# A change to a kernel

A Trainium2 kernel in raw Bass. Each change is traced through the code before it is run; then its result is given, and at the end why.

## The inputs

From the reference program:

~~~python
kernel_name = 'mk_macaron_d1_jaxref_r8_d6e7a3'
_drawn_inputs = setup_inputs
def setup_inputs(seed: int=0):
    np.random.seed(seed)
    _w = jnp.asarray
    def _L0_attn_setup():
        import jax, jax.numpy as jnp
        import numpy as np
        C = 128
        H = 16
        K = 2
        B, N = (4, 512)
        def _heads(t):
            shp = t.shape
            d = shp[-1] // H
            t = t.reshape(shp[:-1] + (H, d))
            return jnp.swapaxes(t, -2, -3)
        key = jax.random.key(seed)
        ks_ = jax.random.split(key, 12)
        s = 1.0 / np.sqrt(C)
        inp = {'x': jax.random.normal(ks_[0], (B, N, C), dtype=jnp.float32), 'Wq': jax.random.normal(ks_[1], (C, C), dtype=jnp.float32) * s, 'bq': jnp.zeros((C,), dtype=jnp.float32), 'Wk': jax.random.normal(ks_[2], (K, C, C), dtype=jnp.float32) * s, 'bk': jnp.zeros((K, C), dtype=jnp.float32), 'Wv': jax.random.normal(ks_[3], (K, C, C), dtype=jnp.float32) * s, 'bv': jnp.zeros((K, C), dtype=jnp.float32), 'Wo': jax.random.normal(ks_[4], (C, C), dtype=jnp.float32) * s, 'bo': jnp.zeros((C,), dtype=jnp.float32), 'ln_g': jnp.ones((C,), dtype=jnp.float32), 'ln_b': jnp.zeros((C,), dtype=jnp.float32)}
        return inp
    _L0_attn_in = _L0_attn_setup()
    def _L0_ffn_setup():
        import jax, jax.numpy as jnp
        import numpy as np
        B, T, DIM = (2, 256, 128)
        H, DH, E, K = (16, 64, 8, 2)
        key = jax.random.key(seed)
        ks = jax.random.split(key, 7)
        s = 0.02
        return {'x': jax.random.normal(ks[0], (B, T, DIM), jnp.float32), 'Wq': jax.random.normal(ks[1], (H, DH, DIM), jnp.float32) * s, 'Wk': jax.random.normal(ks[2], (H, DH, DIM), jnp.float32) * s, 'Wv': jax.random.normal(ks[3], (E, DH, DIM), jnp.float32) * s, 'Ws': jax.random.normal(ks[4], (H, E, DIM), jnp.float32) * s, 'Wd': jax.random.normal(ks[5], (H, E, DIM), jnp.float32) * s, 'Wo': jax.random.normal(ks[6], (E, DIM, DH), jnp.float32) * s}
    _L0_ffn_in = _L0_ffn_setup()
    _d = {'L0_attn_x': _L0_attn_in['x'], 'L0_attn_Wq': _L0_attn_in['Wq'], 'L0_attn_bq': _L0_attn_in['bq'], 'L0_attn_Wk': _L0_attn_in['Wk'], 'L0_attn_bk': _L0_attn_in['bk'], 'L0_attn_Wv': _L0_attn_in['Wv'], 'L0_attn_bv': _L0_attn_in['bv'], 'L0_attn_Wo': _L0_attn_in['Wo'], 'L0_attn_bo': _L0_attn_in['bo'], 'L0_attn_ln_g': _L0_attn_in['ln_g'], 'L0_attn_ln_b': _L0_attn_in['ln_b'], 'L0_ffn_Wq': _L0_ffn_in['Wq'], 'L0_ffn_Wk': _L0_ffn_in['Wk'], 'L0_ffn_Wv': _L0_ffn_in['Wv'], 'L0_ffn_Ws': _L0_ffn_in['Ws'], 'L0_ffn_Wd': _L0_ffn_in['Wd'], 'L0_ffn_Wo': _L0_ffn_in['Wo']}
    _x0 = _d['L0_attn_x']
    _d['L0_attn_x'] = jax.random.normal(jax.random.fold_in(jax.random.key(seed), 1), (32, 256, 128), dtype=_x0.dtype)
    del _x0
    return _d
def setup_inputs(seed=0):
    import zlib
    import numpy as np
    out = dict(_drawn_inputs(seed))
    spreads = {'L0_attn_bq': (0.0, 0.1),
     'L0_attn_bk': (0.0, 0.614),
     'L0_attn_bv': (0.0, 0.597),
     'L0_attn_bo': (0.0, 0.1),
     'L0_attn_ln_g': (1.0, 0.2),
     'L0_attn_ln_b': (0.0, 0.1)}
    factors = {'L0_ffn_Wq': 8.0,
     'L0_ffn_Wk': 8.0,
     'L0_ffn_Wv': 4.11,
     'L0_ffn_Ws': 5.856,
     'L0_ffn_Wd': 6.32,
     'L0_ffn_Wo': 4.148}
    for name, (base, spread) in spreads.items():
        noise = np.random.default_rng([zlib.crc32(name.encode()), seed]).standard_normal(out[name].shape)
        drawn = base * np.exp(spread * noise) if base else spread * noise
        out[name] = jnp.asarray(drawn.astype(out[name].dtype))
    for name, factor in factors.items():
        out[name] = (out[name] * factor).astype(out[name].dtype)
    return out
~~~

## The kernel

This version passes the check below. Parts that the changes do not touch are left out, as marked.

~~~python
from contextlib import ExitStack
import concourse.bass as bass
from concourse import mybir
F32 = mybir.dt.float32
F32R = mybir.dt.float32r
ALU = mybir.AluOpType
ACT = mybir.ActivationFunctionType
AX_X = mybir.AxisListType.X
P = 128
TK = 16
# ... lines 11 to 17 stand in the diff
    NSEQ, T, C = x.shape
    NT = T // P
    E, DH = WoT.shape[1], WoT.shape[0]
    H = WqT.shape[1] // DH
    HP = H // 2
    NG = T // TK
    NP = 2 * NG
    G2 = 2 * E
    HR = P // G2
# ... lines 27 to 35 stand in the diff
    assert NSEQ > LEAD
    order = [(s, True) for s in range(LEAD)]
    for s in range(NSEQ):
        order.append((s, False))
        if s + LEAD < NSEQ:
            order.append((s + LEAD, True))
    NPASS = len(order)
    total = NPASS * H
    attend_at = {k + 2: s for k, (s, first) in enumerate(order) if first}
    ctx = ExitStack()
    with ctx:
        def sb(name, shape, dtype=F32):
            return ctx.enter_context(nc.sbuf_tensor(name, shape, dtype))
# ... lines 49 to 57 left out
        wq = sb("wq", [P, 2, H * DH], F32R)
        wk = sb("wk", [P, 2, H * DH], F32R)
        wv = sb("wv", [P, 2, E * DH], F32R)
        wg = sb("wg", [P, 2, H * G2], F32R)
        wo = sb("wo", [P, E, C])
# ... lines 63 to 70 left out
        X = sb("X", [P, XRING, NT, C])
        XN = sb("XN", [P, 2, NT, C])
        XNT = sb("XNT", [P, T])
        XQ = sb("XQ", [P, 2, 2, T], F32R)
        XK = sb("XK", [P, 2, 2, T], F32R)
        STAT = sb("STAT", [P, 3, NT, 6])
# ... lines 77 to 86 stand in the diff
        GM = sb("GM", [P, NP, 2, E])
        MAXV = sb("MAXV", [P, NP * 2])
        MAXR = sb("MAXR", [P, NP * 2])
        SG = sb("SG", [P, NP, E])
        MIX = sb("MIX", [P, 2, NG, E])
        MASK = sb("MASK", [P, 3, NP, E])
        PJ_GE = sb("PJ_GE", [DH + 2 * G2, T, E])
        PJ = PJ_GE[0:DH, :, :]
        GE = PJ_GE[DH:DH + 2 * G2, :, :]
        PR = sb("PR", [P, NG, DH])
        BLK = sb("BLK", [P, 2, QG * 2, TK * E])
        MT = sb("MT", [P, 2, NC, QG * HP])
        BT = sb("BT", [P, 2, 2, QG, P])
        VT = sb("VT", [P, T, HP])
        V = sb("V", [P, 2, NT, HP, P])
        PB = sb("PB", [P, 3, NT, T])
        PT = sb("PT", [P, 4, NT, T])
        NMAX = sb("NMAX", [P, 4, NT])
        SUM = sb("SUM", [P, 2, NT, 2, HP])
        SUMT = sb("SUMT", [P, NT, 2, P])
# ... lines 107 to 113 stand in the diff
        AQ = sb("AQ", [P, T])
        AO = sb("AO", [P, NT, C])
        AON = sb("AON", [P, NT, C])
        AOT = sb("AOT", [P, T])
        psS = [pb(f"psS{i}", [P, NT, T]) for i in range(2)]
        psT = [pb(f"psT{i}", [P, NT, T]) for i in range(2)]
        psO = pb("psO", [P, T])
        psM = [pb(f"psM{i}", [P, 512]) for i in range(MISC)]
        raw_q = VT[:, 0:P, :].rearrange("p t h -> p (t h)")
        raw_k = VT[:, P:T, :].rearrange("p t h -> p (t h)")
        raw_g = V[:, 1, 0, 4:6, :].rearrange("p h d -> p (h d)")
        raw_v = V[:, 1, 0, 0:4, :].rearrange("p h d -> p (h d)")
        def sem(name):
            return ctx.enter_context(nc.semaphore(name))
        s_const = sem("s_const")
# ... lines 129 to 136 stand in the diff
        s_max = sem("s_max")
        s_exp = sem("s_exp")
        s_turn = sem("s_turn")
        s_pt = sem("s_pt")
        s_pv = sem("s_pv")
        s_at = sem("s_at")
        s_whi = sem("s_whi")
        s_wlo = sem("s_wlo")
        s_resid = sem("s_resid")
        s_power = sem("s_power")
# ... lines 147 to 150 left out
        s_qkhi = sem("s_qkhi")
        s_sig = sem("s_sig")
        s_pick = sem("s_pick")
        s_mask = sem("s_mask")
        s_mix = sem("s_mix")
        s_mt = sem("s_mt")
        s_bt = sem("s_bt")
        s_sumt = sem("s_sumt")
        s_masked = sem("s_masked")
        s_blk = sem("s_blk")
        s_s0 = sem("s_s0")
        s_bo = sem("s_bo")
# ... lines 163 to 170 stand in the diff
            turn = [0]
            uses = [0] * MISC
            frees = [0] * MISC
            def bank(key, parts=1):
# ... lines 175 to 183 left out
            def full(ins, key):
                ins.then_inc(s_fill[filled[key][0]], 1)
            def split_terms(M, j, w, i, x2):
                columns = slice(i * P, (i + 1) * P)
                dst = M[:, j * T:(j + 1) * T]
                eng.matmul(dst, w[:, 0, columns], x2[:, 0, :], start=True, stop=False)
                eng.matmul(dst, w[:, 0, columns], x2[:, 1, :], start=False, stop=False)
                return eng.matmul(dst, w[:, 1, columns], x2[:, 0, :], start=False, stop=True)
            def turn_x(p):
                eng.wait_ge(s_norm[0], p + 1)
                for key, turner in (("xq", ident), ("xk", keyorder)):
                    M = bank((key, p))
                    for n in range(NT):
                        ins = eng.transpose(M[:, n * P:(n + 1) * P], XN[:, 0, n, :], turner[:, :])
                    full(ins, (key, p))
            def gates(p):
                eng.wait_ge(*drained["xq", p])
                M = bank(("ge", p), 2)
                for r in range(R):
                    ins = split_terms(M, r, wg, r, XQ[:, p % 2, :, :])
                full(ins, ("ge", p))
            def values_project(p, i):
                eng.wait_ge(*drained["xk", p])
                M = bank(("pj", p, i), 2)
                for j in range(2):
                    ins = split_terms(M, j, wv, 2 * i + j, XK[:, p % 2, :, :])
                full(ins, ("pj", p, i))
# ... lines 211 to 220 left out
            def turn_gates(p):
                eng.wait_ge(*drained["ge", p])
                M = bank(("gs", p))
                for g in range(NG):
                    src = GE[:, g * TK:(g + 1) * TK, :].rearrange("p t h -> p (t h)")
                    ins = eng.transpose(M[:, g * 2 * G2:(g + 1) * 2 * G2], src, ident[DH:DH + 2 * G2, DH:DH + 2 * G2])
                full(ins, ("gs", p))
            def mix_values(p, c):
# ... lines 229 to 238 left out
            def turn_mixed(p, i):
                jt, hp0 = i // 2, 4 * (i % 2)
                for c in range(NC if i == 0 else 0):
                    eng.wait_ge(*drained["vt", p, c])
                M = bank(("v", p, i))
# ... lines 244 to 272 stand in the diff
                if n >= 2:
                    eng.wait_ge(s_pt, n - 1)
                for it in range(NT):
# ... lines 276 to 299 left out
            def turn_attended(p, c):
# ... lines 301 to 303 left out
                for j in range(QG):
                    src = AT[:, p % 2, (c * QG + j) * TK:(c * QG + j + 1) * TK, :].rearrange("p t h -> p (t h)")
                    ins = eng.transpose(M[:, j * P:(j + 1) * P], src, ident[:, :])
                full(ins, ("an", p, c))
            def spread(p, c):
                eng.wait_ge(*drained["an", p, c])
                eng.wait_ge(s_blk, NC * p + c + 1)
# ... lines 311 to 315 left out
                full(ins, ("ot", p, c))
            def combine(p, n):
                for c in range(NC if n == 0 else 0):
# ... lines 319 to 325 stand in the diff
                M = bank(("axt", s))
                for n in range(NT):
                    ins = eng.transpose(M[:, n * P:(n + 1) * P], XN[:, 1, n, :], ident[:, :])
                full(ins, ("axt", s))
            def attend_kv(s, n):
                if s == n == 0:
                    eng.wait_ge(s_resid, 5)
                eng.wait_ge(*drained["axt", s])
# ... lines 334 to 360 left out
            def attend_out(s):
                eng.wait_ge(*drained["aot", s])
                M = bank(("ay", s))
                for n in range(NT):
# ... lines 365 to 429 stand in the diff
                b, value = filled[key]
                eng.wait_ge(s_fill[b], value)
                return psM[b]
            def give(ins, key):
                ins.then_inc(drained[key][0], 1)
            def exponentials(n):
                p, h = divmod(n, H)
                r, o, par, hp = n % 4, p % 2, h % 2, h // 2
# ... lines 438 to 446 left out
            def keep_probs(n):
                eng.wait_ge(s_turn, n + 1)
                if n >= 4 and n % 2 == 0:
                    eng.wait_ge(s_pv, n // 2 - 1)
                eng.activation(PT[:, n % 4, :, :], psT[n % 2][:, :, :], ACT.Copy).then_inc(s_pt, 1)
            def split_x(p):
# ... lines 453 to 460 stand in the diff
                if p >= 1:
                    b, value = filled["gs", p - 1]
                    eng.wait_ge(s_fill[b], value)
# ... lines 464 to 467 left out
            def keep_projected(p, i):
# ... lines 469 to 474 left out
            def keep_turned_values(p, i):
                half = NG // 2
# ... lines 477 to 489 left out
            def keep_mixed(p, c):
                M = take(("vt", p, c))
                if c == 0 and p >= 1:
                    b, value = filled["v", p - 1, 3]
                    eng.wait_ge(s_fill[b], value)
                give(eng.activation(VT[:, c * QG * TK:(c + 1) * QG * TK, :], M[:, :].rearrange("p (t h) -> p t h", h=HP), ACT.Copy),
                     ("vt", p, c))
            def keep_turned_mixed(p, i):
                jt, hp0 = i // 2, 4 * (i % 2)
                M = take(("v", p, i))
# ... lines 500 to 512 stand in the diff
                    b, value = filled[("ot", p, c - 2) if c >= 2 else ("ot", p - 1, c + 2)]
                    eng.wait_ge(s_fill[b], value)
                give(eng.activation(AN[:, c % 2, :, :], M[:, :].rearrange("p (j t) -> p j t", j=QG), ACT.Copy), ("an", p, c))
            def keep_spread(p, c):
                M = take(("ot", p, c))
                if c == 0 and p >= 1:
# ... lines 519 to 525 stand in the diff
                if s >= 1:
                    b, value = filled["aq", s - 1]
                    eng.wait_ge(s_fill[b], value)
                give(eng.activation(XNT[:, :], M[:, 0:T], ACT.Copy), ("axt", s))
            def keep_attend_product(s):
                M = take(("ao", s))
                if s >= 1:
                    eng.wait_ge(s_norm[2], s)
                give(eng.activation(AO[:, :, :], M[:, 0:NT * C].rearrange("p (n c) -> p n c", n=NT), ACT.Copy), ("ao", s))
            eng.dma_start(keyorder[:], order_d).then_inc(s_const, 16)
# ... lines 536 to 579 stand in the diff
            stats = [0, 0, 0]
            def take(key):
                b, value = filled[key]
                eng.wait_ge(s_fill[b], value)
                return psM[b]
            def give(ins, key):
                ins.then_inc(drained[key][0], 1)
            def picked(ins):
                ins.then_inc(s_pick, 1)
                picks[0] += 1
                eng.wait_ge(s_pick, picks[0])
# ... lines 591 to 609 left out
            def norm_finish(q):
                s, _ = order[q]
                if q >= 1:
                    b, value = filled["xk", q - 1]
                    eng.wait_ge(s_fill[b], value)
                normalise(0, q, lambda n: X[:, s % XRING, n, :], lambda n: XN[:, 0, n, :])
# ... lines 616 to 618 left out
            def split_x(p):
                for i, (key, XD) in enumerate((("xq", XQ), ("xk", XK))):
                    b, _ = filled[key, p]
                    eng.wait_ge(s_xhi, 2 * p + i + 1)
                    give(eng.tensor_tensor(XD[:, p % 2, 1, :], psM[b][:, 0:T], XD[:, p % 2, 0, :].bitcast(F32), ALU.subtract), (key, p))
            def keep_gates(p):
                M = take(("ge", p))
                if p >= 1:
                    b, value = filled["gs", p - 1]
                    eng.wait_ge(s_fill[b], value)
# ... lines 629 to 632 left out
            def keep_projected(p, i):
                M = take(("pj", p, i))
                if i == 0 and p >= 1:
                    b, value = filled["pr", p - 1, 1]
# ... lines 637 to 692 stand in the diff
                if p >= 2:
                    eng.wait_ge(s_pv, HP * (p - 1))
                give(eng.tensor_copy(V[:, p % 2, jt, hp0:hp0 + 4, :], M[:, :].rearrange("p (j t) -> p j t", j=4)), ("v", p, i))
            def keep_product(n):
                p, h = divmod(n, H)
                eng.wait_ge(s_pv, n // 2 + 1)
                if h == 0 and p >= 2:
                    b, value = filled["an", p - 2, NC - 1]
                    eng.wait_ge(s_fill[b], value)
# ... lines 702 to 722 left out
            def keep_attended(p, c):
                M = take(("an", p, c))
                if c >= 2 or p >= 1:
                    b, value = filled[("ot", p, c - 2) if c >= 2 else ("ot", p - 1, c + 2)]
                    eng.wait_ge(s_fill[b], value)
                give(eng.tensor_copy(AN[:, c % 2, :, :], M[:, :].rearrange("p (j t) -> p j t", j=QG)), ("an", p, c))
            def add_out(p, n):
                xs = X[:, order[p][0] % XRING, n, :]
                M = take(("out", p, n))
                give(eng.scalar_tensor_tensor(xs, M[:, 0:C], 0.5, xs, ALU.mult, ALU.add), ("out", p, n))
# ... lines 733 to 765 left out
            def attend_finish_back(s):
                if s >= 1:
                    b, value = filled["aot", s - 1]
                    eng.wait_ge(s_fill[b], value)
                normalise(2, s, lambda n: AO[:, n, :], lambda n: AON[:, n, :])
            def attend_gain(s):
                M = take(("aot", s))
                if s >= 1:
                    b, value = filled["ay", s - 1]
                    eng.wait_ge(s_fill[b], value)
                give(eng.tensor_scalar(AOT[:, :], M[:, 0:T], lng[:, 0:1], lnb[:, 0:1], ALU.mult, ALU.add), ("aot", s))
            def attend_add(s):
# ... lines 778 to 847 stand in the diff
                eng.wait_ge(s_stat[k], 4 * i + 4)
                if i >= 1:
                    eng.wait_ge(s_norm[k], i)
                eng.tensor_scalar(RSTD[:, k, :], MV[:, k, :, 1], EPS, None, ALU.add).then_inc(s_rstd[k], 1)
                eng.wait_ge(s_rstd[k], 2 * i + 1)
                eng.tensor_tensor(RSTD[:, k, :], RSTD[:, k, :], power[:, :], ALU.pow).then_inc(s_rstd[k], 1)
            def value_blocks(p, b):
# ... lines 855 to 861 left out
                for par in range(2):
                    dst = BT[:, b % 2, par, :, :].rearrange("p k (t h) -> p k t h", h=HP)
                    shares = MT[:, par, b, :].rearrange("p (k h) -> p k h", h=HP).unsqueeze(2).to_broadcast(shape)
                    eng.tensor_tensor(dst, shares, d4, ALU.mult).then_inc(s_bt, 1)
            def mask_blocks(p, c):
# ... lines 867 to 869 left out
                if c >= 2 or p >= 1:
                    f, value = filled[("ot", p, c - 2) if c >= 2 else ("ot", p - 1, c + 2)]
                    eng.wait_ge(s_fill[f], value)
                dst = BLK[:, c % 2, :, :].rearrange("p a (t e) -> p a t e", e=E)
                shares = MASK[:, p % 3, c * QG * 2:(c + 1) * QG * 2, :].unsqueeze(2).to_broadcast(shape)
                d4 = delta[:, :].rearrange("p (t e) -> p t e", e=E).unsqueeze(1).to_broadcast(shape)
                eng.tensor_tensor(dst, shares, d4, ALU.mult).then_inc(s_blk, 1)
            def attend_bias(s):
                eng.wait_ge(*drained["ay", s])
                xn = X[:, s % XRING, :, :]
# ... lines 880 to 919 stand in the diff
                eng.wait_ge(*drained["out", p, 1])
                eng.dma_start(out[s].rearrange("(n p) c -> p n c", p=P), X[:, s % XRING]).then_inc(s_out[s % XRING], 16)
            load_x(0)
            for dst, src in ((ident[:], ident_d), (raw_g, WgT), (raw_q, WqT)):
                eng.dma_start(dst, src).then_inc(s_const, 16)
            load_x(1)
            for dst, src in ((delta, delta_d), (token, token_d), (group, group_d), (ramp, ramp_d), (headmask, heads_d),
                             (awq, aWq), (awkv, aWkv), (awo, aWo)):
                eng.dma_start(dst[:], src).then_inc(s_late, 16)
            for half in range(2):
                eng.dma_start(wo[half * DH:(half + 1) * DH], WoT).then_inc(s_late, 16)
            for dst, src in ((bq, b_q), (lng, ln_g), (lnb, ln_b)):
# ... lines 932 to 946 stand in the diff
    import numpy as np
    import concourse.bacc as bacc
# ... lines 949 to 988 left out
~~~

## The check

Each version is built for the chip and then run in the instruction-level simulator with its race detector on. The run must end, and the outputs must be finite and agree with the reference within bounds. A version can fail by a data race, a semaphore race, a deadlock, NaN or inf, wrong values, a read of memory that it has not written, or a refusal by the build. The simulator fills memory that was never written with NaN and refuses most reads of bytes that still belong to an earlier tile. The race detector takes semaphore waits and drains, with what follows from them, as order. Queue order serves between TensorE's matmuls and transposes, except in the row-tile case below; on another engine it does not order a compute instruction's write after an earlier compute instruction's read, whatever the distance. It also counts as data races, when nothing orders them, two engines on one PSUM bank and 32-partition quadrant, reads included; two matmuls from different row tiles of one tiling mode into one bank and quadrant; and two Pool instructions in which different Q7 cores both read or both write the same 16 partitions, the cores being counted from each operand's start partition. A wait on an engine's compute instruction covers its earlier compute instructions. Most reads of SBUF or PSUM bytes last written under another tensor's name are refused, padding included.

## Change 1, to the kernel above

~~~diff
--- before.py
+++ after.py
@@ -11,7 +11,7 @@
 EPS = 1e-5
 MISC = 3
 XRING = 8
-LEAD = 4
+LEAD = 5
 LOWEST = -3.0e38
 def macaron_kernel(nc, x, WqT, WkT, WvT, WgT, WoT, aWq, aWkv, aWo, b_q, b_kv, b_o, ln_g, ln_b,
                    ident_d, order_d, delta_d, token_d, group_d, ramp_d, heads_d, out):
@@ -27,9 +27,8 @@
     R = H // HR
     QG = 4
     NC = NG // QG
-    CH = 2
-    NCH = HP // CH
-    QRING = 3
+    CG = 2
+    HG = 2 * CG
     QSCALE = float(DH) ** -0.5
     SSCALE = (1.0 / 512.0) ** 2
     assert C == P and 2 * DH == P and TK * HP == P and TK * E == P and T == 2 * P and H == 16
@@ -77,10 +76,8 @@
         MV = sb("MV", [P, 3, NT, 2])
         RSTD = sb("RSTD", [P, 3, NT])
         power = sb("power", [P, NT])
-        LO = sb("LO", [P, 2, CH, T], F32R)
-        QS = sb("QS", [P, QRING, CH, 2, T], F32R)
-        KS = sb("KS", [P, QRING, CH, 2, T], F32R)
-        KL = sb("KL", [P, QRING, CH, T], F32R)
+        HL = sb("HL", [P, CG, 4, T], F32R)
+        SK = sb("SK", [P, 2, CG, 2, 3, T], F32R)
         GS = sb("GS", [P, NP, 2, E])
         F1 = sb("F1", [P, NP, 2, E])
         FW = sb("FW", [P, NP, 2, E])
@@ -107,7 +104,7 @@
         RSUM = sb("RSUM", [P, NG, 2])
         AT = sb("AT", [P, 2, T, HP])
         AN = sb("AN", [P, 2, QG, P])
-        OT = sb("OT", [P, E, T])
+        OT = sb("OT", [P, T, E])
         KV = sb("KV", [P, NT, 4 * C])
         S0 = sb("S0", [P, C])
         ST = sb("ST", [P, C])
@@ -129,8 +126,8 @@
         s_late = sem("s_late")
         s_x = [sem(f"s_x{i}") for i in range(XRING)]
         s_out = [sem(f"s_out{i}") for i in range(XRING)]
-        s_qmove = [sem(f"s_qmove{i}") for i in range(2)]
-        s_kmove = [sem(f"s_kmove{i}") for i in range(2)]
+        s_move = [sem(f"s_move{i}") for i in range(2)]
+        s_zero = sem("s_zero")
         s_fill = [sem(f"s_fill{i}") for i in range(MISC)]
         s_free = [sem(f"s_free{i}") for i in range(MISC)]
         s_score = sem("s_score")
@@ -163,8 +160,9 @@
         CONST = 16 * 6
         LATE = 16 * 15
         filled, drained = {}, {}
-        def chunk_of(n):
-            return divmod(n + 6, 2 * CH)
+        def project_slot(n):
+            g, i = divmod(n + 6, HG)
+            return CG * g + i if i < CG and 0 <= g < total // HG else None
         block = ctx.enter_context(nc.Block())
         @block.tensor
         def _(eng):
@@ -244,29 +242,23 @@
                 for j in range(4):
                     ins = eng.transpose(M[:, j * P:(j + 1) * P], VT[:, jt * P:(jt + 1) * P, hp0 + j], ident[:, :])
                 full(ins, ("v", p, i))
-            def project(c, k):
-                p, i = divmod(c, NCH)
-                w, xt = ((wq, XQ), (wk, XK))[k]
-                eng.wait_ge(*drained[("xq", "xk")[k], p])
-                M = bank(("qk", c, k))
-                for j in range(CH):
-                    ins = split_terms(M, j, w, CH * i + j, xt[:, p % 2, :, :])
-                full(ins, ("qk", c, k))
+            def project(c):
+                p, i = divmod(c, HP)
+                eng.wait_ge(*drained["xk", p])
+                M = bank(("qk", c))
+                split_terms(M, 0, wk, i, XK[:, p % 2, :, :])
+                full(split_terms(M, 1, wq, i, XQ[:, p % 2, :, :]), ("qk", c))
             def scores(n):
-                p, h = divmod(n, H)
-                par, c, j = h % 2, n // (2 * CH), h // 2 % CH
-                ring, own = c % QRING, slice(par * DH, par * DH + DH)
-                if h % (2 * CH) == 0:
-                    eng.wait_ge(*drained["qk", c, 0])
-                    eng.wait_ge(*drained["qk", c, 1])
-                    eng.wait_ge(s_qmove[c % 2], 32 * (c // 2 + 1))
-                    eng.wait_ge(s_kmove[c % 2], 32 * (c // 2 + 1))
+                par, (g, i) = n % 2, divmod(n // 2, CG)
+                if n % HG == 0:
+                    eng.wait_ge(s_move[g % 2], 64 * (g // 2 + 1))
                 if n >= 2:
                     eng.wait_ge(s_exp, n - 1)
+                stack = SK[:, g % 2, i, par, :, :]
                 for it in range(NT):
-                    q = QS[:, ring, j, par, it * P:(it + 1) * P]
-                    eng.matmul(psS[n % 2][:, it, :], q, KS[:, ring, j, par, :], start=True, stop=False)
-                    ins = eng.matmul(psS[n % 2][:, it, :], q[own], KL[own, ring, j, :], start=False, stop=True)
+                    q = stack[:, 1, it * P:(it + 1) * P]
+                    eng.matmul(psS[n % 2][:, it, :], q, stack[:, 0, :], start=True, stop=False)
+                    ins = eng.matmul(psS[n % 2][:, it, :], q, stack[:, 2, :], start=False, stop=True)
                 ins.then_inc(s_score, 1)
             def turn_probs(n):
                 eng.wait_ge(s_exp, n + 1)
@@ -319,7 +311,7 @@
                     eng.wait_ge(*drained["ot", p, c])
                 M = bank(("out", p, n))
                 for e in range(E):
-                    ins = eng.matmul(M[:, 0:C], OT[:, e, n * P:(n + 1) * P], wo[:, e, :], start=e == 0, stop=e == E - 1)
+                    ins = eng.matmul(M[:, 0:C], OT[:, n * P:(n + 1) * P, e], wo[:, e, :], start=e == 0, stop=e == E - 1)
                 full(ins, ("out", p, n))
             def attend_turn(s):
                 eng.wait_ge(s_norm[1], s + 1)
@@ -365,65 +357,68 @@
                     ins = eng.matmul(M[:, n * C:(n + 1) * C], AOT[:, n * P:(n + 1) * P], awo[:, :], start=True, stop=True)
                 full(ins, ("ay", s))
             eng.wait_ge(s_const, CONST)
-            for n in range(-H, total + H):
+            for n in range(-2 * H, total + H):
                 p, h = divmod(n, H)
-                more, done = p + 1 < NPASS, 0 <= p - 1 < NPASS
+                early, more, done = 0 <= p + 2 < NPASS, 0 <= p + 1 < NPASS, 0 <= p - 1 < NPASS
                 s = attend_at.get(p)
-                c, phase = chunk_of(n)
+                c = project_slot(n)
                 if 0 <= n + 1 < total:
                     scores(n + 1)
-                if h == 0 and more:
-                    turn_x(p + 1)
-                    if p < 0:
-                        eng.wait_ge(s_wlo, 4)
-                if h == 1 and more:
-                    gates(p + 1)
-                if h == 2 and more:
-                    values_project(p + 1, 0)
-                if h == 3 and more:
-                    values_project(p + 1, 1)
-                if phase < 2 and 0 <= c < total // (2 * CH):
-                    project(c, phase)
                 if 0 <= n - 1 < total:
                     turn_probs(n - 1)
-                if h == 4 and more:
+                if h == 0 and 0 <= p < NPASS:
+                    turn_mixed(p, 0)
+                    turn_mixed(p, 2)
+                if h == 1 and more:
                     turn_values(p + 1, 0)
+                if h == 2 and more:
                     turn_values(p + 1, 1)
-                if h == 5 and more:
-                    turn_gates(p + 1)
                 if h == 2 and done:
                     sums(p - 1)
-                if 4 <= h < 8 and done:
-                    turn_attended(p - 1, h - 4)
-                if 5 <= h < 9 and done:
-                    spread(p - 1, h - 5)
-                if h == 9 and done:
-                    combine(p - 1, 0)
-                    combine(p - 1, 1)
+                if h == 4 and 0 <= p < NPASS:
+                    turn_mixed(p, 1)
+                    turn_mixed(p, 3)
+                if h == 4 and done:
+                    turn_attended(p - 1, 0)
+                    turn_attended(p - 1, 1)
+                if h in (5, 6) and done:
+                    turn_attended(p - 1, h - 3)
+                if h == 8 and early:
+                    turn_x(p + 2)
+                if h == 9 and early:
+                    if p == -2:
+                        eng.wait_ge(s_wlo, 4)
+                    gates(p + 2)
+                if h == 10 and early:
+                    turn_gates(p + 2)
+                if h in (12, 14) and early:
+                    values_project(p + 2, (h - 12) // 2)
+                if h in (10, 12) and done:
+                    combine(p - 1, (h - 10) // 2)
                 if s is not None:
-                    if h == 1:
+                    if h == 3:
                         attend_turn(s)
-                    if h == 2:
+                    if h == 4:
                         attend_kv(s, 0)
-                    if h == 3:
+                    if h == 5:
                         attend_kv(s, 1)
                         attend_q(s)
-                    if h == 6:
+                    if h == 7:
                         attend_state(s)
                     if h == 8:
                         attend_product(s)
-                    if h == 10:
+                    if h == 12:
                         attend_turn_back(s)
-                    if h == 11:
+                    if h == 13:
                         attend_out(s)
+                if c is not None:
+                    project(c)
                 if n % 2 == 1 and 0 <= n - 3 < total:
                     product(n - 3)
-                if 11 <= h < 15 and more:
-                    mix_values(p + 1, h - 11)
-                if 14 <= h and more:
-                    if h == 15:
-                        for i in range(4):
-                            turn_mixed(p + 1, i)
+                if 5 <= h < 9 and done:
+                    spread(p - 1, h - 5)
+                if h in (9, 11, 13, 15) and more:
+                    mix_values(p + 1, (h - 9) // 2)
         @block.scalar
         def _(eng):
             def take(key):
@@ -453,8 +448,8 @@
                 for key, XD in (("xq", XQ), ("xk", XK)):
                     M = take((key, p))
                     if p >= 2:
-                        last = filled["qk", NCH * (p - 2) + NCH - 1, int(key == "xk")]
-                        eng.wait_ge(s_fill[last[0]], last[1])
+                        b, value = filled["qk", HP * (p - 1) - 1]
+                        eng.wait_ge(s_fill[b], value)
                     eng.activation(XD[:, p % 2, 0, :], M[:, 0:T], ACT.Copy).then_inc(s_xhi, 1)
             def keep_gates(p):
                 M = take(("ge", p))
@@ -500,13 +495,12 @@
                 if i == 0 and p >= 2:
                     eng.wait_ge(s_pv, HP * (p - 1))
                 give(eng.activation(V[:, p % 2, jt, hp0:hp0 + 4, :], M[:, :].rearrange("p (j t) -> p j t", j=4), ACT.Copy), ("v", p, i))
-            def round_qk(c, k):
-                ring, stack = c % QRING, (QS, KS)[k]
-                M = take(("qk", c, k))
-                if c >= QRING:
-                    eng.wait_ge(s_score, 2 * CH * (c - QRING + 1))
-                src = M[:, :].rearrange("p (j t) -> p j t", j=CH).unsqueeze(2).to_broadcast([P, CH, 2, T])
-                eng.activation(stack[:, ring, :, :, :], src, ACT.Copy, scale=(QSCALE, 1.0)[k]).then_inc(s_qkhi, 1)
+            def round_qk(c):
+                g, i = divmod(c, CG)
+                M = take(("qk", c))
+                if g >= 1:
+                    eng.wait_ge(s_move[(g - 1) % 2], 64 * ((g - 1) // 2 + 1))
+                eng.activation(HL[:, i, 0:2, :], M[:, :].rearrange("p (k t) -> p k t", k=2), ACT.Copy).then_inc(s_qkhi, 1)
             def keep_attended(p, c):
                 M = take(("an", p, c))
                 if c >= 2 or p >= 1:
@@ -519,7 +513,7 @@
                     b, value = filled["out", p - 1, 1]
                     eng.wait_ge(s_fill[b], value)
                 n = QG * TK
-                give(eng.activation(OT[:, :, c * n:(c + 1) * n].rearrange("p e t -> p t e"),
+                give(eng.activation(OT[:, c * n:(c + 1) * n, :],
                                     M[:, :].rearrange("p (t e) -> p t e", e=E), ACT.Copy), ("ot", p, c))
             def keep_attend_x(s):
                 M = take(("axt", s))
@@ -536,44 +530,47 @@
             eng.dma_start(raw_v, WvT).then_inc(s_const, 16)
             eng.dma_start(raw_k, WkT).then_inc(s_const, 16)
             eng.wait_ge(s_const, CONST)
-            for raw, w in ((raw_q, wq), (raw_k, wk), (raw_v, wv), (raw_g, wg)):
-                eng.activation(w[:, 0, :], raw, ACT.Copy).then_inc(s_whi, 1)
-            for n in range(-H, total + H):
+            for raw, w, scale in ((raw_q, wq, QSCALE), (raw_k, wk, 1.0), (raw_v, wv, 1.0), (raw_g, wg, 1.0)):
+                eng.activation(w[:, 0, :], raw, ACT.Copy, scale=scale).then_inc(s_whi, 1)
+            for n in range(-2 * H, total + H):
                 p, h = divmod(n, H)
-                more, done = p + 1 < NPASS, 0 <= p - 1 < NPASS
+                early, more, done = 0 <= p + 2 < NPASS, 0 <= p + 1 < NPASS, 0 <= p - 1 < NPASS
                 s = attend_at.get(p)
-                c, phase = chunk_of(n)
+                c = project_slot(n)
+                if 0 <= n - 1 < total:
+                    keep_probs(n - 1)
                 if 0 <= n + 1 < total:
                     exponentials(n + 1)
-                if 0 <= n - 1 < total:
-                    keep_probs(n - 1)
-                if h == 0 and more:
-                    split_x(p + 1)
-                if h == 1 and more:
-                    keep_gates(p + 1)
-                if 2 <= h < 4 and more:
-                    keep_projected(p + 1, h - 2)
-                if phase < 2 and 0 <= c < total // (2 * CH):
-                    round_qk(c, phase)
-                if h == 4 and more:
-                    keep_turned_values(p + 1, 0)
-                    keep_turned_values(p + 1, 1)
-                if h == 5 and more:
-                    keep_turned_gates(p + 1)
-                if h in (4, 6) and done:
-                    keep_attended(p - 1, h - 4)
-                if 5 <= h < 9 and done:
-                    keep_spread(p - 1, h - 5)
+                if h == 0 and 0 <= p < NPASS:
+                    keep_turned_mixed(p, 0)
+                    keep_turned_mixed(p, 2)
+                if h in (1, 2) and more:
+                    keep_turned_values(p + 1, h - 1)
+                if h == 4 and 0 <= p < NPASS:
+                    keep_turned_mixed(p, 1)
+                if h == 4 and done:
+                    keep_attended(p - 1, 0)
+                if h == 5 and done:
+                    keep_attended(p - 1, 2)
+                if h == 8 and early:
+                    split_x(p + 2)
+                if h == 9 and early:
+                    keep_gates(p + 2)
+                if h == 10 and early:
+                    keep_turned_gates(p + 2)
+                if h in (12, 14) and early:
+                    keep_projected(p + 2, (h - 12) // 2)
                 if s is not None:
-                    if h == 1:
+                    if h == 3:
                         keep_attend_x(s)
                     if h == 8:
                         keep_attend_product(s)
-                if 11 <= h < 15 and more:
-                    keep_mixed(p + 1, h - 11)
-                if h == 15 and more:
-                    keep_turned_mixed(p + 1, 0)
-                    keep_turned_mixed(p + 1, 2)
+                if c is not None:
+                    round_qk(c)
+                if 5 <= h < 9 and done:
+                    keep_spread(p - 1, h - 5)
+                if h in (9, 11, 13, 15) and more:
+                    keep_mixed(p + 1, (h - 9) // 2)
         @block.vector
         def _(eng):
             picks = [0]
@@ -637,56 +634,48 @@
                     eng.wait_ge(s_fill[b], value)
                 give(eng.tensor_copy(PJ[:, :, 4 * i + 1:4 * i + 4:2].rearrange("p t j -> p j t"),
                                      M[DH:2 * DH, :].rearrange("p (j t) -> p j t", j=2)), ("pj", p, i))
-            def remainder_qk(c, k):
-                ring, scale = c % QRING, (QSCALE, 1.0)[k]
-                b, _ = filled["qk", c, k]
-                eng.wait_ge(s_qkhi, 2 * c + k + 1)
-                if k == 0 and c >= 2:
-                    eng.wait_ge(s_qmove[c % 2], 32 * (c // 2))
-                stack, low = ((QS, LO[:, c % 2, :, :]), (KS, KL[:, ring, :, :]))[k]
-                give(eng.scalar_tensor_tensor(low, psM[b][:, :].rearrange("p (j t) -> p j t", j=CH), scale,
-                                              stack[:, ring, :, 0, :].bitcast(F32), ALU.mult, ALU.subtract), ("qk", c, k))
+            def remainder_qk(c):
+                i = c % CG
+                b, _ = filled["qk", c]
+                eng.wait_ge(s_qkhi, c + 1)
+                give(eng.tensor_tensor(HL[:, i, 2:4, :], psM[b][:, :].rearrange("p (k t) -> p k t", k=2),
+                                       HL[:, i, 0:2, :].bitcast(F32), ALU.subtract), ("qk", c))
             gall, f1, fw, gm = ([t[:, :, :, :].rearrange("p a b e -> p (a b) e") for t in (GS, F1, FW, GM)])
             choices = [P, 2 * NP, E]
             ramps = ramp[:, :].unsqueeze(1).to_broadcast(choices)
             def over_e(t):
                 return t[:, :].unsqueeze(2).to_broadcast(choices)
-            def pick_value(values):
-                picked(eng.tensor_reduce(MAXV[:, :], values, AX_X, ALU.max))
-                picked(eng.tensor_tensor(fw, values, over_e(MAXV), ALU.is_equal))
+            def largest(out, values):
+                picked(eng.tensor_reduce(out[:, :], values, AX_X, ALU.max))
+            def where_equal(dst, values, top):
+                picked(eng.tensor_tensor(dst, values, over_e(top), ALU.is_equal))
+            def rank():
                 picked(eng.tensor_tensor(fw, fw, ramps, ALU.mult))
-            def pick_first(chosen):
-                picked(eng.tensor_reduce(MAXR[:, :], fw, AX_X, ALU.max))
-                picked(eng.tensor_tensor(chosen, fw, over_e(MAXR), ALU.is_equal))
-            def choose(p, part):
-                if part == 0:
-                    eng.wait_ge(*drained["gs", p])
-                    if p == 0:
-                        eng.wait_ge(s_late, LATE)
-                    pick_value(gall)
-                if part == 1:
-                    pick_first(f1)
-                    picked(eng.scalar_tensor_tensor(gm, f1, LOWEST, gall, ALU.mult, ALU.add))
-                if part == 2:
-                    pick_value(gm)
-                if part == 3:
-                    pick_first(gm)
-                    if p >= 3:
-                        eng.wait_ge(s_blk, NC * (p - 2))
-                    eng.tensor_tensor(MASK[:, p % 3, :, :], F1[:, :, 1, :], GM[:, :, 1, :], ALU.add).then_inc(s_mask, 1)
-                    picked(eng.tensor_tensor(F1[:, :, 0, :], F1[:, :, 0, :], GM[:, :, 0, :], ALU.add))
-                if part == 4:
-                    eng.wait_ge(s_sig, p + 1)
-                    picked(eng.tensor_scalar(SG[:, :, :], SG[:, :, :], 1.0, None, ALU.add))
-                    picked(eng.reciprocal(SG[:, :, :], SG[:, :, :]))
-                    eng.tensor_tensor(MIX[:, :, :, :].rearrange("p a g e -> p g a e"),
-                                      F1[:, :, 0, :].rearrange("p (g a) e -> p g a e", a=2),
-                                      SG[:, :, :].rearrange("p (g a) e -> p g a e", a=2), ALU.mult).then_inc(s_mix, 1)
-                    eng.wait_ge(s_mix, p + 1)
-                    if p >= 1:
-                        eng.wait_ge(s_bt, 2 * NC * p)
-                    eng.transpose(MT[:, :, :, :].rearrange("p a b c -> p (a b c)"),
-                                  MIX[:, :, :, :].rearrange("p a g e -> p (a g e)")).then_inc(s_mt, 1)
+            def start_choice(p):
+                eng.wait_ge(*drained["gs", p])
+                if p == 0:
+                    eng.wait_ge(s_late, LATE)
+                largest(MAXV, gall)
+            def without_first():
+                picked(eng.scalar_tensor_tensor(gm, f1, LOWEST, gall, ALU.mult, ALU.add))
+            def join_choices(p):
+                if p >= 3:
+                    eng.wait_ge(s_blk, NC * (p - 2))
+                eng.tensor_tensor(MASK[:, p % 3, :, :], F1[:, :, 1, :], GM[:, :, 1, :], ALU.add).then_inc(s_mask, 1)
+                picked(eng.tensor_tensor(F1[:, :, 0, :], F1[:, :, 0, :], GM[:, :, 0, :], ALU.add))
+            def sigmoid(p):
+                eng.wait_ge(s_sig, p + 1)
+                picked(eng.tensor_scalar(SG[:, :, :], SG[:, :, :], 1.0, None, ALU.add))
+                picked(eng.reciprocal(SG[:, :, :], SG[:, :, :]))
+            def mix(p):
+                eng.tensor_tensor(MIX[:, :, :, :].rearrange("p a g e -> p g a e"),
+                                  F1[:, :, 0, :].rearrange("p (g a) e -> p g a e", a=2),
+                                  SG[:, :, :].rearrange("p (g a) e -> p g a e", a=2), ALU.mult).then_inc(s_mix, 1)
+                eng.wait_ge(s_mix, p + 1)
+                if p >= 1:
+                    eng.wait_ge(s_bt, 2 * NC * p)
+                eng.transpose(MT[:, :, :, :].rearrange("p a b c -> p (a b c)"),
+                              MIX[:, :, :, :].rearrange("p a g e -> p (a g e)")).then_inc(s_mt, 1)
             def keep_turned_mixed(p, i):
                 jt, hp0 = i // 2, 4 * (i % 2)
                 M = take(("v", p, i))
@@ -778,70 +767,97 @@
                 M = take(("ay", s))
                 xs = X[:, s % XRING, :, :].rearrange("p n c -> p (n c)")
                 give(eng.tensor_tensor(xs, M[:, 0:NT * C], xs, ALU.add), ("ay", s))
-            norm_statistics(0)
-            norm_finish(0)
-            for i, (raw, w) in enumerate(((raw_q, wq), (raw_k, wk), (raw_v, wv), (raw_g, wg))):
+            for half in range(2):
+                rows = slice(DH - half * DH, 2 * DH - half * DH)
+                eng.memset(SK[rows, :, :, half, 2, :], 0.0).then_inc(s_zero, 1)
+            for i, (raw, w, scale) in enumerate(((raw_q, wq, QSCALE), (raw_k, wk, 1.0), (raw_v, wv, 1.0), (raw_g, wg, 1.0))):
                 eng.wait_ge(s_whi, i + 1)
-                eng.tensor_tensor(w[:, 1, :], raw, w[:, 0, :].bitcast(F32), ALU.subtract).then_inc(s_wlo, 1)
+                eng.scalar_tensor_tensor(w[:, 1, :], raw, scale, w[:, 0, :].bitcast(F32), ALU.mult, ALU.subtract).then_inc(s_wlo, 1)
             eng.wait_ge(s_late, LATE)
             eng.tensor_tensor(awq[:, :], awq[:, :], ident[:, :], ALU.add).then_inc(s_resid, 1)
             for i in range(4):
                 columns = slice(i * C, (i + 1) * C)
                 eng.tensor_tensor(awkv[:, columns], awkv[:, columns], ident[:, :], ALU.add).then_inc(s_resid, 1)
-            for n in range(-H, total + H):
+            for n in range(-2 * H, total + H):
                 p, h = divmod(n, H)
-                more, done = p + 1 < NPASS, 0 <= p - 1 < NPASS
+                early, more, done = 0 <= p + 2 < NPASS, 0 <= p + 1 < NPASS, 0 <= p - 1 < NPASS
                 s = attend_at.get(p)
-                c, phase = chunk_of(n)
+                c = project_slot(n)
                 if 0 <= n + 1 < total:
                     greatest(n + 1)
                 if n % 2 == 0 and 0 <= n - 4 < total:
                     keep_product(n - 4)
-                if h == 0 and more:
-                    split_x(p + 1)
-                if h == 1 and more:
-                    keep_gates(p + 1)
-                if h == 3 and done:
-                    scale_mask(p - 1)
-                if 2 <= h < 4 and more:
-                    keep_projected(p + 1, h - 2)
-                if phase < 2 and 0 <= c < total // (2 * CH):
-                    remainder_qk(c, phase)
-                if h == 1 and done:
+                if h == 0 and done:
                     spread_sums(p - 1)
-                if h in (5, 7) and done:
-                    keep_attended(p - 1, h - 4)
+                if early:
+                    if h == 2:
+                        norm_statistics(p + 2)
+                    if h == 7:
+                        norm_finish(p + 2)
+                    if h == 11:
+                        start_choice(p + 2)
+                    if h == 12:
+                        where_equal(fw, gall, MAXV)
+                        rank()
+                    if h == 13:
+                        largest(MAXR, fw)
+                        where_equal(f1, fw, MAXR)
+                    if h == 14:
+                        without_first()
+                    if h == 15:
+                        largest(MAXV, gm)
+                if more:
+                    if h == 0:
+                        where_equal(fw, gm, MAXV)
+                        rank()
+                    if h == 1:
+                        largest(MAXR, fw)
+                        where_equal(gm, fw, MAXR)
+                    if h == 3:
+                        join_choices(p + 1)
+                    if h == 5:
+                        sigmoid(p + 1)
+                    if h == 6:
+                        mix(p + 1)
                 if s is not None:
                     if h == 0:
                         attend_statistics(s)
-                    if h == 1:
+                    if h == 2:
                         attend_finish(s)
-                    if h == 2:
+                if h == 2 and done:
+                    scale_mask(p - 1)
+                if h == 4 and 0 <= p < NPASS:
+                    keep_turned_mixed(p, 3)
+                if h == 4 and done:
+                    keep_attended(p - 1, 1)
+                if h == 6 and done:
+                    keep_attended(p - 1, 3)
+                if h == 8 and early:
+                    split_x(p + 2)
+                if h == 9 and early:
+                    keep_gates(p + 2)
+                if h in (12, 14) and early:
+                    keep_projected(p + 2, (h - 12) // 2)
+                if h in (10, 12) and done:
+                    add_out(p - 1, (h - 10) // 2)
+                if s is not None:
+                    if h == 4:
                         attend_kv(s, 0)
-                    if h == 3:
+                    if h == 5:
                         attend_kv(s, 1)
                         attend_q(s)
-                    if h == 6:
+                    if h == 7:
                         attend_state(s)
                     if h == 9:
                         attend_statistics_back(s)
-                    if h == 10:
+                    if h == 11:
                         attend_finish_back(s)
+                    if h == 12:
                         attend_gain(s)
-                    if h == 11:
+                    if h == 13:
                         attend_add(s)
-                if 6 <= h < 11 and more:
-                    choose(p + 1, h - 6)
-                if h == 9 and done:
-                    add_out(p - 1, 0)
-                    add_out(p - 1, 1)
-                if h == 15 and more:
-                    keep_turned_mixed(p + 1, 1)
-                    keep_turned_mixed(p + 1, 3)
-                if h == 14 and 0 <= p + 2 < NPASS:
-                    norm_statistics(p + 2)
-                if h == 15 and 0 <= p + 2 < NPASS:
-                    norm_finish(p + 2)
+                if c is not None:
+                    remainder_qk(c)
         @block.gpsimd
         def _(eng):
             def deviation(k, i):
@@ -880,40 +896,43 @@
                 eng.tensor_tensor(xn, xn, bo[:, :].unsqueeze(1).to_broadcast([P, NT, C]), ALU.add).then_inc(s_bo, 1)
             eng.memset(power[:, :], -0.5).then_inc(s_power, 1)
             eng.wait_ge(s_power, 1)
-            deviation(0, 0)
-            eng.wait_ge(s_late, LATE)
-            for n in range(-H, total + H):
+            for n in range(-2 * H, total + H):
                 p, h = divmod(n, H)
-                more, done = p + 1 < NPASS, 0 <= p - 1 < NPASS
+                early, more, done = 0 <= p + 2 < NPASS, 0 <= p + 1 < NPASS, 0 <= p - 1 < NPASS
                 s = attend_at.get(p)
-                if s is not None:
-                    if h == 0:
-                        deviation(1, s)
-                    if h == 10:
-                        deviation(2, s)
-                    if h == 11:
-                        attend_bias(s)
-                if 4 <= h < 8 and done:
-                    mask_blocks(p - 1, h - 4)
-                if 11 <= h < 15 and more:
-                    value_blocks(p + 1, h - 11)
-                if h == 14 and 0 <= p + 2 < NPASS:
+                if n == -H:
+                    eng.wait_ge(s_late, LATE)
+                if s is not None and h == 1:
+                    deviation(1, s)
+                if h == 3 and early:
                     deviation(0, p + 2)
+                if 3 <= h < 7 and done:
+                    mask_blocks(p - 1, h - 3)
+                if h in (7, 8) and more:
+                    value_blocks(p + 1, h - 7)
+                if s is not None and h == 10:
+                    deviation(2, s)
+                if h in (10, 12) and more:
+                    value_blocks(p + 1, (h - 10) // 2 + 2)
+                if s is not None and h == 14:
+                    attend_bias(s)
         @block.sync
         def _(eng):
             def load_x(s):
                 if s >= XRING:
                     eng.wait_ge(s_out[s % XRING], 16 * (s // XRING))
                 eng.dma_start(X[:, s % XRING], x[s].rearrange("(n p) c -> p n c", p=P)).then_inc(s_x[s % XRING], 16)
-            def move_qk(c, k):
-                ring = c % QRING
-                eng.wait_ge(*drained["qk", c, k])
+            def move_qk(g):
+                for i in range(CG):
+                    eng.wait_ge(*drained["qk", CG * g + i])
+                if g == 0:
+                    eng.wait_ge(s_zero, 2)
+                if g >= 2:
+                    eng.wait_ge(s_score, HG * (g - 1))
                 for par in range(2):
                     own, other = slice(par * DH, par * DH + DH), slice(DH - par * DH, 2 * DH - par * DH)
-                    if k == 0:
-                        eng.dma_start(QS[other, ring, :, par, :].bitcast(F32), LO[own, c % 2, :, :].bitcast(F32)).then_inc(s_qmove[c % 2], 16)
-                    else:
-                        eng.dma_start(KS[other, ring, :, par, :].bitcast(F32), KS[own, ring, :, par, :].bitcast(F32)).then_inc(s_kmove[c % 2], 16)
+                    eng.dma_start(SK[own, g % 2, :, par, 0:3, :].bitcast(F32), HL[own, :, 0:3, :].bitcast(F32)).then_inc(s_move[g % 2], 16)
+                    eng.dma_start(SK[other, g % 2, :, par, 0:2, :].bitcast(F32), HL[own, :, 0:4:3, :].bitcast(F32)).then_inc(s_move[g % 2], 16)
             def store(p):
                 s, _ = order[p]
                 eng.wait_ge(*drained["out", p, 0])
@@ -932,15 +951,16 @@
                 eng.dma_start(dst[:, :], src.rearrange("(p a) -> p a", a=1)).then_inc(s_late, 16)
             for dst, src in ((bkv, b_kv), (bo, b_o)):
                 eng.dma_start(dst[:, :], src.partition_broadcast(P)).then_inc(s_late, 16)
-            for n in range(-H, total + H):
+            load_x(2)
+            for n in range(-2 * H, total + H):
                 p, h = divmod(n, H)
-                c, phase = chunk_of(n)
-                if phase < 2 and 0 <= c < total // (2 * CH):
-                    move_qk(c, phase)
-                if h == 9 and 0 <= p - 1 < NPASS and not order[p - 1][1]:
+                g, i = divmod(n + 6, HG)
+                if i == 1 and 0 <= g < total // HG:
+                    move_qk(g)
+                if h == 13 and 0 <= p - 1 < NPASS and not order[p - 1][1]:
                     store(p - 1)
-                if h == 12 and 0 <= p + 2 < NPASS and order[p + 2][1] and order[p + 2][0] >= 2:
-                    load_x(order[p + 2][0])
+                if h == 14 and 0 <= p + 3 < NPASS and order[p + 3][1] and order[p + 3][0] >= 3:
+                    load_x(order[p + 3][0])
             for i in range(XRING):
                 eng.wait_ge(s_out[i], 16 * (NSEQ // XRING))
 def kernel(**inputs):
~~~

### Trace

1. The diff, in order.
- `LEAD` 4 to 5: `order`, `attend_at`, the `X` ring.
- `LO/QS/KS/KL` become `HL` [P,2,4,T] and `SK` [P,2,2,2,3,T].
- `OT` becomes [P,T,E], with its writer and `combine`.
- `s_qmove/s_kmove` become `s_move[2]` and `s_zero`.
- `project_slot` replaces `chunk_of`; `project(c)` fills one bank with K and Q; `scores` reads `SK`.
- The tensor, scalar, vector, Pool and sync loops start at -2*H; bank work moves to other `h`.
- QSCALE moves into `wq`.
- `choose` is split over periods, `move_qk` issues four DMAs, and `load_x` comes one period earlier.

2. Does the new stack compute the same score? `HL` holds K hi, Q hi, K lo, Q lo. The own half of `SK` receives 0:3. The other half receives `0:4:3`, which is K hi and Q lo. Slot 1 times slot 0 gives (Qhi+Qlo)Khi; slot 1 times slot 2 gives Qhi·Klo if the other half of slot 2 is zero. `half`=0 clears rows 64:128 of par 0 and `half`=1 clears rows 0:64 of par 1, both the other halves. `move_qk(0)` waits `s_zero` 2. The values agree, and every byte has a writer. QSCALE is 1/8, exact, and is applied to both the high and low parts of `wq`.

3. Are `HL` and `SK` reused safely? Group g at c=2g, 2g+1: the scalar engine waits `s_move[(g-1)%2]` for 64*((g-1)//2+1). Four DMAs of 16 give 64, so group 0 asks for nothing, group 1 for s_move[0]≥64, group 3 for s_move[0]≥128. The vector write follows through `s_qkhi` ≥ c+1. `SK[g%2]` is rewritten after `s_score` ≥ 4(g-1), which is the last score of group g-2. Full counts are used, as the Trainium skill's DMA page requires, and group g+2's DMAs on a semaphore start only after group g's were awaited. Ordered.

4. Space: 4+12+12+6 = 34 KiB leaves and 8+24 = 32 KiB arrives. `OT` keeps its size. Nothing grows.

5. Does `XQ/XK` survive long enough? The last `project` of pass p-2 is c=8p-9, at n=16(p-2)+7; `split_x(p)` is at h=8 and waits that fill. Pass p's first project is at 16(p-1)+10. `drained["xk",p]` is given by vector after `xq`, so one wait covers both.

6. Does `LEAD`=5 keep the residual order? Seq 0: first pass 0, attention at p=2, second pass 5, normalised from p=3 h=2. Middle, seq 5: pass 6, attention 8, second pass 15. Last, seq 31: pass 58, attention 60, second pass 63 normalised at p=61. The attention's program position is earlier each time. Ring slot 0 for seq 8 is loaded at p=9, and seq 0 is stored at p=6, so the sync queue does not block itself.

7. Does the split choice lose state? `mix(p+1)` at h=6 precedes `start_choice(p+2)` at h=11, and each `picked` is waited for. `join_choices(p+1)` needs `s_blk` for pass p-2, finished in period p-1. Both hold.

8. `turn_mixed(p,1)` and (p,3) are at h=4, `product(16p)` at h=3. Heads 0 to 7 use only hp 0 to 3, which i=0 and i=2 provide at h=0. The wait inside `product` is left out, so nothing is drawn from it. `VT` for p+1 is written at h=9, after `filled["v",p,3]`.

9. With only `MISC = 3` banks, can a drain depend on a later fill? Consider h=5 in a period with `done` and `s`, first p=2 (s=0, p-1=1). The tensor engine's bank requests are, in order:
- `turn_attended(p-1, 2)`: key an2
- `attend_kv(s, 1)`: its KV half
- `attend_q(s)`: key aq
- then, at the end of the iteration, `spread(p-1, 0)`: key ot0
`product` writes `psO` and takes no misc bank. No `project` falls here: (h+6)%4 = 3.

10. Who drains an2? The scalar engine, with `keep_attended(p-1, 2)` at h=5. It holds `filled[("ot", p, c - 2) if c >= 2 ...]`, so for c=2 it waits for the fill of ot0, because AN[0] is still needed by spread 0. ot0 is the fourth request after an2 inclusive. The body of `bank` is left out, but its state is `turn = [0]` with per-bank `uses` and `frees`, a rotation over three. With an2 on bank b, the KV half takes b+1, aq takes b+2, and ot0 returns to b. The tensor engine then waits for b to be freed by an2's drain, and that drain waits for ot0's fill.

11. Could another engine break the cycle? `b` is freed only by `give(..., ("an", p, c))` on scalar, behind that wait. The fill of ot0 comes only from the blocked queue. Vector drains KV and aq, which frees b+1 and b+2 but not b. The Trainium skill states that ScalarE queues are strict FIFO and that matmuls keep program order, so neither request is overtaken.

12. Do the neighbours escape? At h=6 the requests are an3, `project`, spread 1: three banks, so ot1 does not land on an3's. At h=5 with `s` None, an2 and ot0 are adjacent in rotation. The old schedule put an2 at h=6 after spread 0 at h=5, so its wait was already met. In the new one, p=0 and p=1 pass, since `attend_at` begins at 2.

13. The `OT` layout: writer `OT[:, c*n:(c+1)*n, :]` and reader `OT[:, n*P:(n+1)*P, e]` agree; the stride only costs time.

14. Weighing: data movement and values close. The cycle of step 10 is met in period 2 on every schedule, provided the hidden `bank` rotates as its state suggests. The forecast is a hang: tensor waiting on a free bank, scalar waiting on the fill of ot0.

Verdict before the run: it deadlocks (chance of passing: 17 in 100).

### Result

The version was refused by the build.

~~~text
AssertionError: memset: ap has dtype dt.float32r, which MEMSET cannot write (the compiler back end fails NEFF generation with NCC_IXCG864, an ISA check); memset a float32 bitcast of the access pattern instead, ap.bitcast(dt.float32), which fills it with the constant's float32 bits (a float32r matmul truncates the low 12 mantissa bits of whatever the tile holds)
  line 1006, in kernel: macaron_kernel(nc, *args, out)
  line 574, in macaron_kernel: @block.vector
  line 772, in _: eng.memset(SK[rows, :, :, half, 2, :], 0.0).then_inc(s_zero, 1)
~~~

## Trying a fix

The message says that `memset` was given an access pattern of dtype float32r, which MEMSET cannot write. Change 1 declares `SK` with `F32R`, and in the vector block the new line `eng.memset(SK[rows, :, :, half, 2, :], 0.0)` clears the other halves of slot 2 with that dtype unchanged. The build stops at line 772, the first pass of `for half in range(2)`. A repair can hand the same bytes over as float32, with the count on `s_zero` kept at 2. A bitcast at the memset does that; declaring `SK` as float32 would instead change the operands of the `scores` matmuls. The only other printed memset writes `power`, which has the default float32. The DMAs into `SK` already bitcast both sides, so one line is at fault.

~~~diff
--- before.py
+++ after.py
@@ -770,5 +770,5 @@
             for half in range(2):
                 rows = slice(DH - half * DH, 2 * DH - half * DH)
-                eng.memset(SK[rows, :, :, half, 2, :], 0.0).then_inc(s_zero, 1)
+                eng.memset(SK[rows, :, :, half, 2, :].bitcast(F32), 0.0).then_inc(s_zero, 1)
             for i, (raw, w, scale) in enumerate(((raw_q, wq, QSCALE), (raw_k, wk, 1.0), (raw_v, wv, 1.0), (raw_g, wg, 1.0))):
                 eng.wait_ge(s_whi, i + 1)
~~~

The view covers the same elements, float32 zero has the same bits, and space and semaphore counts stay as they are, so the refusal should go. The refusal came before any run, so it hid the cycle of steps 9 to 11: at h=5 of period 2, `spread(p - 1, 0)` likely wants the bank of an2, whose drain waits for that spread's fill. A deadlock is the likely next result, and it weighs heavily against a pass. Chance of passing: 9 in 100.

The patched version was refused by the build.

~~~text
ValueError: Unable to balance aps with more than 3 dims for APs SK and HL with shapes [64, 2, 2, 256] and [64, 2, 2, 256]; aps [[6144, 64], [1536, 2], [256, 2], [1, 256]] and [[2048, 64], [1024, 2], [768, 2], [1, 256]]
  line 1006, in kernel: macaron_kernel(nc, *args, out)
  line 919, in macaron_kernel: @block.sync
  line 959, in _: move_qk(g)
  line 935, in move_qk: eng.dma_start(SK[other, g % 2, :, par, 0:2, :].bitcast(F32), HL[own, :, 0:4:3, :].bitcast(F32)).then_inc(s_move[g % 2], 16)
~~~

### A second try, on top of the first

The first fault is gone: the memset now builds, and a fault that its refusal hid shows. The message says that `SK` and `HL`, both [64, 2, 2, 256], cannot be balanced in 3 dims. Change 1's `HL[own, :, 0:4:3, :]` steps 768 between its slots and 1024 between chunks, so its four dims cannot merge. A repair has to move one slot per DMA: [64, 2, 256] each. That makes six DMAs a group, and both `s_move` waits must rise from 64 to 96. The cycle of steps 9 to 11 stands behind this refusal too. `spread(p - 1, 0)` likely needs an2's bank, three requests on among three. Requesting an2 after `attend_q(s)` makes the two adjacent. Moving `spread` up instead would put `ot` 3 ahead of `ao`, against the scalar engine's order at h=8.

~~~diff
--- before.py
+++ after.py
@@ -252,5 +252,5 @@
                 par, (g, i) = n % 2, divmod(n // 2, CG)
                 if n % HG == 0:
-                    eng.wait_ge(s_move[g % 2], 64 * (g // 2 + 1))
+                    eng.wait_ge(s_move[g % 2], 96 * (g // 2 + 1))
                 if n >= 2:
                     eng.wait_ge(s_exp, n - 1)
@@ -382,6 +382,4 @@
                     turn_attended(p - 1, 0)
                     turn_attended(p - 1, 1)
-                if h in (5, 6) and done:
-                    turn_attended(p - 1, h - 3)
                 if h == 8 and early:
                     turn_x(p + 2)
@@ -412,4 +410,6 @@
                     if h == 13:
                         attend_out(s)
+                if h in (5, 6) and done:
+                    turn_attended(p - 1, h - 3)
                 if c is not None:
                     project(c)
@@ -500,5 +500,5 @@
                 M = take(("qk", c))
                 if g >= 1:
-                    eng.wait_ge(s_move[(g - 1) % 2], 64 * ((g - 1) // 2 + 1))
+                    eng.wait_ge(s_move[(g - 1) % 2], 96 * ((g - 1) // 2 + 1))
                 eng.activation(HL[:, i, 0:2, :], M[:, :].rearrange("p (k t) -> p k t", k=2), ACT.Copy).then_inc(s_qkhi, 1)
             def keep_attended(p, c):
@@ -933,5 +933,6 @@
                     own, other = slice(par * DH, par * DH + DH), slice(DH - par * DH, 2 * DH - par * DH)
                     eng.dma_start(SK[own, g % 2, :, par, 0:3, :].bitcast(F32), HL[own, :, 0:3, :].bitcast(F32)).then_inc(s_move[g % 2], 16)
-                    eng.dma_start(SK[other, g % 2, :, par, 0:2, :].bitcast(F32), HL[own, :, 0:4:3, :].bitcast(F32)).then_inc(s_move[g % 2], 16)
+                    for k in range(2):
+                        eng.dma_start(SK[other, g % 2, :, par, k, :].bitcast(F32), HL[own, :, 3 * k, :].bitcast(F32)).then_inc(s_move[g % 2], 16)
             def store(p):
                 s, _ = order[p]
~~~

Each new DMA has three dims, and 2 × (1 + 2) × 16 = 96 matches both waits; every semaphore still counts one group at a time. At h=5 the requests become KV, aq, an2, ot0, so ot0 takes the KV bank, which the vector engine drains. At h=6 an3, `project` and ot1 stay as they were. The risks left are another cycle or a race on a left-out wait in the rearranged schedule, which keeps the odds near even. Chance of passing: 52 in 100.

The patched version passed the check.

The run confirms that the build accepts the bitcast and the split DMAs and that 96 matches both waits; the patched version was not run on a chip. The patch cures both refusals at the price of two more DMAs per group. One slot per DMA was not the only repair, as the second try had it: looping over the chunks instead of the slots would also give three dims. The moved `turn_attended` was not tested alone and rests on the left-out body of `bank`, so the cycle is not proven.

## Why change 1 failed

Slicing keeps the dtype given at allocation, and by the build's own message MEMSET cannot write float32r. Before the change no printed memset touched a float32r tensor. The second rule is the build's too: a DMA is refused if more than three dims are left on either side once those that merge on that side are merged. The two slots of `SK` are adjacent and would merge alone, but those of `HL` are 768 apart, and that one side keeps the fourth dim. Before the change each printed move copied one slot, `par`, per DMA, so neither side needed a fourth dim.

On a chip. The build refuses this version, so no program exists and nothing reaches a chip.

The trace in hindsight. Step 2 went wrong. It examined which rows `half` clears and concluded "every byte has a writer", but never asked whether a memset may write the dtype of `SK`, nor how many dims `0:4:3` leaves a DMA with. Step 3 counted the increments of the four DMAs without checking that each could be built. Step 4 counted the space of `SK` rightly but without noting `F32R`. Step 14 then took data movement as closed and forecast a hang, which a version that does not build cannot reach. The allocation, the memset and the DMA are all printed. `move_qk` bitcasts its operands, while activation and tensor_tensor results go straight into F32R tensors, so legality had to be settled for each instruction kind.

Steps 9 to 11 forecast a bank cycle at h=5. No run had the two refusals mended and change 1's request order kept, so it is neither confirmed nor refuted. It is likely only, since it assumes that `bank` rotates and that each hidden caller takes one bank. The patched version does not have this cycle: it requests `an` 2 after `attend_q(s)`, directly before `ot` 0. Even if real, it would come after the build's refusals.

To carry over. When a change adds a memset, follow the sliced operand back to its allocation and check the dtype against what MEMSET can write: float32r is refused, while a float32 bitcast of the same bytes is accepted. When it adds a DMA over a stepped slice, merge the dims of each side and count what is left: more than three on either side is refused, even if the other side alone would fit. Settle such build legality before tracing semaphores and banks.
